# A change to a kernel

A Trainium2 kernel in raw Bass. Each change is traced through the code before it is run; then its result is given, and at the end why.

## The inputs

From the reference program:

~~~python
kernel_name = 'mk_adj_resnorm_d1_adj_r2_369131'
_drawn_inputs = setup_inputs
def setup_inputs(seed: int=0):
    np.random.seed(seed)
    _w = jnp.asarray
    def _rec_inputs():
        import jax
        import jax.numpy as jnp
        _gk = jax.random.key(seed)
        x = -9.806e-05 + 1 * jax.random.normal(jax.random.fold_in(_gk, 1), (8192, 128), jnp.float32)
        _a = jax.random.bernoulli(jax.random.fold_in(_gk, 2), 0.00195312, (8192, 8192))
        _a = jnp.logical_or(_a, jnp.swapaxes(_a, -1, -2))
        _a = jnp.logical_or(_a, jnp.eye(8192, dtype=bool))
        _af = _a.astype(jnp.float32)
        _af = _af * jax.random.uniform(jax.random.fold_in(_gk, 3), (8192, 8192), jnp.float32, 0.05, 1)
        adj = _af
        return (x, adj)
    x, adj = _rec_inputs()
    def _L0_gnn_setup():
        import jax, jax.numpy as jnp
        import numpy as np
        def _lap_mul(A, x):
            d = 1.0 / jnp.sqrt(jnp.sum(A, axis=-1))
            return d[:, None] * (A @ (d[:, None] * x))
        key = jax.random.key(seed)
        k1, k2, k3, k4, k5, k6 = jax.random.split(key, 6)
        N, D_IN, D_OUT = (2048, 128, 128)
        x = jax.random.normal(k1, (N, D_IN), dtype=jnp.float32)
        A = jax.random.uniform(k2, (N, N), dtype=jnp.float32)
        s1 = 1.0 / np.sqrt(D_IN)
        W1 = jax.random.uniform(k3, (D_IN, D_OUT), minval=-s1, maxval=s1, dtype=jnp.float32)
        b1 = jax.random.uniform(k4, (D_OUT,), minval=-s1, maxval=s1, dtype=jnp.float32)
        W2 = jax.random.uniform(k5, (D_IN, D_OUT), minval=-s1, maxval=s1, dtype=jnp.float32)
        b2 = jax.random.uniform(k6, (D_OUT,), minval=-s1, maxval=s1, dtype=jnp.float32)
        return {'x': x, 'A': A, 'W1': W1, 'b1': b1, 'W2': W2, 'b2': b2, 'sigma': 1, 'k': 4}
    _L0_gnn_all = _L0_gnn_setup()
    _L0_gnn_in = {k: v for k, v in _L0_gnn_all.items() if k in ('W1', 'b1', 'W2', 'b2')}
    del _L0_gnn_all
    return {'x': x, 'adj': adj, 'L0_gnn_W1': _L0_gnn_in['W1'], 'L0_gnn_b1': _L0_gnn_in['b1'], 'L0_gnn_W2': _L0_gnn_in['W2'], 'L0_gnn_b2': _L0_gnn_in['b2']}
def setup_inputs(seed=0):
    import zlib
    import numpy as np
    out = dict(_drawn_inputs(seed))
    spreads = {}
    factors = {}
    for name, (base, spread) in spreads.items():
        noise = np.random.default_rng([zlib.crc32(name.encode()), seed]).standard_normal(out[name].shape)
        drawn = base * np.exp(spread * noise) if base else spread * noise
        out[name] = jnp.asarray(drawn.astype(out[name].dtype))
    for name, factor in factors.items():
        out[name] = (out[name] * factor).astype(out[name].dtype)
    return out
~~~

## The kernel

This version passes the check below. Parts that the changes do not touch are left out, as marked.

~~~python
from contextlib import ExitStack
import concourse.bass as bass
from concourse import mybir
P = 128
N = 8192
D = 128
NB = N // P
SB = 1024
NS = N // SB
BS = SB // P
HP = P // 2
HSB = SB // 2
CH = 512
HB = BS // 2
RING = 3
TOPK = 4
EPS_D2 = 1e-10
EPS_LN = 1e-5
ALU = mybir.AluOpType
ACT = mybir.ActivationFunctionType
AX = mybir.AxisListType
F32 = mybir.dt.float32
# ... lines 23 to 25 left out
TILES_A = NS * NS
TILES_B = NS * (NS - 1) // 2
QB = NS * (NS + 1) // 2
QC = QB + TILES_B
def gnn_kernel(nc, at, xt, x, w12, b1, b2, out, q_dram, xw2_dram, z_dram):
    with ExitStack() as ctx:
        def sb(name, shape, dt=F32):
            return ctx.enter_context(nc.sbuf_tensor(name, shape, dt))
        def sem(name):
            return ctx.enter_context(nc.semaphore(name))
        ring_at = -(-nc.sbuf_base // 32) * 32
        ring = sb("ring", [P, RING, BS, SB])
        Y = sb("Y", [P, NB, D])
        U_at = -(-nc.sbuf_base // 32) * 32
        U = sb("U", [P, N])
# ... lines 41 to 86 left out
        S = part[:, 0, NB * TOPK:2 * NB * TOPK].rearrange("p (b k) -> p b k", k=TOPK)
        topi = part[:, 0, 2 * NB * TOPK:3 * NB * TOPK].bitcast(U32).rearrange("p (b k) -> p b k", k=TOPK)
# ... lines 89 to 92 left out
        G = gath.rearrange("p (q k d) -> p q k d", q=2, k=TOPK)
        ps = ctx.enter_context(nc.psum_tensor("ps", [P, 8, CH], F32))
        PROD, BC, SMALL = 0, 4, 6
# ... lines 96 to 146 left out
        z_staged = sem("z_staged")
        scores_done = sem("scores_done")
        max_done = sem("max_done")
        row_free = sem("row_free")
# ... lines 151 to 165 left out
        Z_OPS, SPLIT_OPS, F_OPS, LN_OPS = 8, 5, 5, 11
        SHARE = 1
        PARTS = 2 * NS - 1
        def products_before(n):
            if n >= TILES_A:
                return QB + n - TILES_A
            i, r = divmod(n, NS)
            return i * (i + 1) // 2 + max(0, r - (NS - 1 - i))
        def over(column, n):
            return column.rearrange("p (b a) -> p b a", a=1).to_broadcast([P, BS, n])
        def plain(engine):
            engine.sem_inc(passed, 1)
# ... lines 178 to 181 left out
        def _(sp):
            for dst, src in ((w12s[:, :], w12), (b1s[:, :], b1), (b2r, b2)):
                sp.dma_start(dst, src).then_inc(consts_in, 16)
            for q in range(2):
                cols = slice(q * N // 2, (q + 1) * N // 2)
                sp.dma_start(xt_all[:, cols], xt[:, cols]).then_inc(xt_in[q], 16)
            def pass_on(slot, h, turn):
                sp.wait_ge(half_sem[2 * slot + h], turn * 16 + 16)
                sp.sem_inc(half_loaded, 1)
            def load(slot, h, tile):
                sp.dma_start(ring[:, slot, h * HB:(h + 1) * HB, :],
                             at[tile, :, h * HB:(h + 1) * HB, :]).then_inc(half_sem[2 * slot + h], 16)
            tiles = [(i, r) for i in range(NS) for r in range(NS)]
            for n, (i, r) in enumerate(tiles):
                for h in range(2):
                    if n:
                        pass_on((n - 1) % RING, h, (n - 1) // RING)
                    if n >= RING:
                        sp.wait_ge(part_done, min(2 * (n - RING) + h + 1, 2 * TILES_A))
                        if products_before(n - RING + 1):
                            sp.wait_ge(w_used[h], products_before(n - RING + 1))
                    load(n % RING, h, i * NS + r)
            for h in range(2):
                pass_on((TILES_A - 1) % RING, h, (TILES_A - 1) // RING)
            def pass_quarter(k, turn):
                sp.wait_ge(quarter_sem[k], turn * 16 + 16)
                sp.sem_inc(quarter_loaded, 1)
            def load_tile(u, tile, fresh=False):
                for k in range(4):
                    if not (fresh and k < 2):
                        pass_quarter((k - 2) % 4, u + (-1 if k < 2 else 0))
                    if isinstance(u, int) and u == 0:
                        sp.wait_ge(part_done, 2 * TILES_A - 4)
                        sp.wait_ge(w_used[1], products_before(TILES_A - 2))
                    else:
                        sp.wait_ge(hi_ready, u * 4 + (k - 3))
                        sp.wait_ge(lo_ready, u * 4 + (k - 3))
                        if k == 3:
                            sp.wait_ge(lo_shared, u)
                    sp.dma_start(raw[:, 2 * k:2 * k + 2, :], at[tile, :, 2 * k:2 * k + 2, :]).then_inc(quarter_sem[k], 16)
            load_tile(0, (NS - 2) * NS, True)
            for m in range(2, NS):
                u0 = m * (m - 1) // 2
                with sp.Fori(0, m) as r:
                    load_tile(r + u0, r + (NS - 1 - m) * NS)
            for k in (2, 3):
                pass_quarter(k, TILES_B - 1)
            for h in range(2):
                sp.wait_ge(staged[h], QC)
                sp.wait_ge(y_lo_ready[h], TILES_B)
                sp.wait_ge(xw2_stored[h], NB // HB // 2 * 16)
            sp.dma_start(Y.rearrange("p (s b) d -> p s (b d)", b=HB),
                         xw2_dram.rearrange("s p c -> p s c")).then_inc(xw2_loaded, 16)
            load_tile(TILES_B, 0, True)
            sp.wait_ge(z_stored, 16 * NS)
            sp.wait_ge(z_step, Z_OPS * NS)
            z_nodes = z_dram.rearrange("(b p) (t d) -> b (p t) d", p=HP, t=2)
            def load_zi(b, q):
                sp.dma_start(zi[:, q, :], z_nodes[bass.ds(b, 1), :, :].rearrange("a p d -> (a p) d")
                             ).then_inc(zi_sem[q], 16)
            for q in range(2):
                load_zi(q, q)
            with sp.Fori(1, NB // 2) as g:
                for q in range(2):
                    sp.wait_ge(diff_done, g * 2 + (q - 1))
                    load_zi(g * 2 + q, q)
            with sp.Fori(1, NS * NS) as c:
                load_tile(c + TILES_B, c)
            for k in (2, 3):
                pass_quarter(k, TILES_B + NS * NS - 1)
        @block.tensor
        def _(pe):
            def open_sums(row):
                if not (isinstance(row, int) and row < 2):
                    pe.wait_ge(sum_kept, row - 1)
                for c in range(2):
                    pe.matmul(ps[:, (row % 2) * 2 + c, :], zeros[:, 0:P], zeros[:, :], start=True, stop=False,
                              skip_group_check=True)
            def product(q, n, row, close=False):
                for c in range(2):
                    for b in range(BS):
                        if c == 0 and b % HB == 0:
                            pe.wait_ge(half_loaded, n * 2 + (1 + b // HB))
                            pe.wait_ge(staged[b // HB], q + 1)
                        mm = pe.matmul(ps[:, (row % 2) * 2 + c, :], ystage[:, b // HB, b % HB, :],
                                       ring[:, n % RING, b, c * CH:(c + 1) * CH],
                                       start=False, stop=(b == BS - 1), skip_group_check=True)
                        if c == 1 and b % HB == HB - 1:
                            mm.then_inc(w_used[b // HB], 1)
            def product_of_parts(q, row):
                u = q - QB if isinstance(q, int) else q + (-QB)
                for k in range(4):
                    h = k // 2
                    pe.wait_ge(hi_ready, u * 4 + (k + 1))
# ... lines 276 to 281 left out
                    for c in range(2):
                        for b in (2 * k, 2 * k + 1):
                            for y, a in ((0, a_hi), (0, a_lo), (1, a_hi)):
                                mm = pe.matmul(ps[:, (row % 2) * 2 + c, :], y_parts[:, h, y, b % HB, :],
                                               a[:, b, c * CH:(c + 1) * CH],
                                               start=False, stop=(k == 3 and b == BS - 1 and y == 1),
                                               skip_group_check=True)
                    mm.then_inc(parts_used, 1)
            def close_sums(q, of_parts=True):
                if not of_parts:
                    pe.wait_ge(w_used[1], q + 1)
                else:
                    pe.wait_ge(parts_used, (q + (1 - QB)) * 4)
                pe.sem_inc(sum_done, 1)
            def spread_d(f):
                pe.wait_ge(diag_ready, f + 1)
                if f:
                    pe.wait_ge(split_step, SPLIT_OPS * f)
                for c in range(2):
                    mm = pe.matmul(ps[:, BC + c, :], ones[:, :],
                                   diag[:, c * HB:(c + 1) * HB, :].rearrange("p b i -> p (b i)"),
                                   start=True, stop=True)
                mm.then_inc(bc_done, 1)
            def squares(f):
                pe.wait_ge(zsq_ready, f + 1)
                for c in range(2):
                    mm = pe.matmul(ps[:, BC + c, :], ones[:, :], zsq[:, c * CH:(c + 1) * CH], start=True, stop=True)
                mm.then_inc(sq_done, 1)
                if f:
                    pe.wait_ge(zt_kept, f)
                for b in range(BS):
                    mm = pe.transpose(ps[:, SMALL + b // HB, (b % HB) * P:(b % HB + 1) * P],
                                      U[:, ((NS - 1 - f) * BS + b) * P:((NS - 1 - f) * BS + b + 1) * P], ident[:, :])
                mm.then_inc(zt_done, 1)
            pe.wait_ge(const_step, 5)
            pe.wait_ge(consts_in, 48)
            pe.matmul(ps[:, SMALL, 0:D], ones[0:1, :], b2r, start=True, stop=True).then_inc(b2_done, 1)
            with pe.Fori(0, NB // HB // 2) as g:
                for q in range(2):
                    pe.wait_ge(xts_ready, g * 2 + (q + 1))
                    pe.wait_ge(proj_kept, g * 4 + 2 * q)
                    for b in range(HB):
                        mm = pe.matmul(ps[:, 2 * q + b // 2, (b % 2) * 2 * D:(b % 2 + 1) * 2 * D],
                                       xts[:, q, b * P:(b + 1) * P], w12s[:, :], start=True, stop=True)
                    mm.then_inc(proj_done, 1)
            pe.wait_ge(proj_kept, 2 * NB // HB)
            pe.wait_ge(b2_kept, 1)
            for i in range(NS):
                q0 = i * (i + 1) // 2
                open_sums(i)
                if i:
                    with pe.Fori(0, i) as k:
                        product(k + q0, k + (NS * i + NS - 1 - i), i)
                pe.wait_ge(row_step, PARTS * (i + 1))
# ... lines 336 to 363 left out
            with pe.Fori(0, NB // 2) as g:
                for q in range(2):
                    pe.wait_ge(z_staged, g * 4 + (2 * q + 2))
                    for cc in range(NS):
                        pair = 2 * (cc % 4)
                        pe.wait_ge(z_lo_ready, cc + 1)
                        pe.wait_ge(folded, g * (2 * NS) + (NS * q + cc + 1))
                        for c in range(2):
# ... lines 372 to 375 left out
                            mm = pe.matmul(ps[:, pair + c, :], negsel[:, :], sqp[:, cols], start=False, stop=True)
                        mm.then_inc(scores_done, 1)
            def turn(i):
                pe.wait_ge(sum_kept, i + (2 * NS))
                pe.wait_ge(ln_step, i * LN_OPS)
                for b in range(BS):
                    mm = pe.transpose(ps[:, BC + b // HB, (b % HB) * P:(b % HB + 1) * P],
                                      acc[:, b * P:(b + 1) * P], ident[:, :])
                mm.then_inc(turned, 1)
            pe.wait_ge(folded, 4 + NS * NB)
            def row_c(i, later):
                row = i + (2 * NS - 1)
                open_sums(row)
                product_of_parts(i * NS + QC, row)
                if later:
                    turn(i - 1)
                with pe.Fori(1, NS) as r:
                    product_of_parts(i * NS + r + QC, row)
                close_sums(i * NS + (QC + NS - 1))
# ... lines 395 to 399 left out
        def _(act):
            def stage(q, j):
                for h in range(2):
                    if not (isinstance(q, int) and q == 0):
                        act.wait_ge(w_used[h], q)
                    act.activation(ystage[:, h, :, :], Y[:, bass.ds(j * BS + h * HB, HB), :],
                                   ACT.Copy).then_inc(staged[h], 1)
            def stage_scaled(q, j):
                act.wait_ge(d_ready, j + 1)
                for h in range(2):
                    if q:
                        act.wait_ge(w_used[h], q)
                    for b in range(HB):
                        blk = j * BS + h * HB + b
                        ins = act.activation(ystage[:, h, b, :], Y[:, blk, :], ACT.Copy, scale=dn[:, blk:blk + 1])
                    ins.then_inc(staged[h], 1)
                act.wait_ge(staged[1], q + 1)
                act.sem_inc(diag_staged, 1)
            def first_of_weights(q, j, h):
                act.activation(y_parts[:, h, 0, :, :], Y[:, bass.ds(j * BS + h * HB, HB), :],
                               ACT.Copy).then_inc(staged[h], 1)
            def first_of_tile(u, k):
                act.wait_ge(quarter_loaded, u * 4 + (k + 1))
                if not (isinstance(u, int) and u == 0):
                    act.wait_ge(parts_used, u * 4 + (k - 3))
                act.activation(a_hi[:, 2 * k:2 * k + 2, :], raw[:, 2 * k:2 * k + 2, :],
                               ACT.Copy).then_inc(hi_ready, 1)
            def first_parts(q, j, between=None):
                u = q - QB if isinstance(q, int) else q + (-QB)
                for h in range(2):
                    if isinstance(u, int) and u == 0:
                        act.wait_ge(w_used[h], q)
                    else:
                        act.wait_ge(parts_used, u * 4 + (2 * h - 2))
                    first_of_weights(q, j, h)
                    for k in (2 * h, 2 * h + 1):
                        first_of_tile(u, k)
                    if h == 0 and between:
                        between()
            act.wait_ge(b2_done, 1)
            act.activation(b2b[:, 0, :], ps[:, SMALL, 0:D], ACT.Copy).then_inc(b2_kept, 1)
            def feed_xt(s, q):
                act.activation(xts[:, q, :], xt_all[:, bass.ds(s * CH, CH)], ACT.Copy).then_inc(xts_ready, 1)
            for q in range(2):
                act.wait_ge(xt_in[q], 16)
            for q in range(2):
                feed_xt(q, q)
            with act.Fori(0, NB // HB // 2) as g:
                for q in range(2):
                    both = ps[:, 2 * q:2 * q + 2, :].rearrange("p c (b w d) -> p (c b) w d", w=2, d=D)
# ... lines 450 to 460 left out
            for i in range(NS):
                q0 = i * (i + 1) // 2
                if i > 1:
                    with act.Fori(1, i) as k:
                        stage(k + q0, k)
                act.wait_ge(rnat_done, i + 1)
# ... lines 467 to 474 left out
            def square(f):
                act.wait_ge(z_step, Z_OPS * (f + 1))
                if f:
                    act.wait_ge(sq_done, f)
                act.activation(zsq, U[:, (NS - 1 - f) * SB:(NS - f) * SB],
                               ACT.Square).then_inc(zsq_ready, 1)
            def store_z(f):
                act.wait_ge(zt_done, f + 1)
                if f:
                    act.wait_ge(z_stored, 16 * f)
                act.activation(z_rows.rearrange("p b d -> p (b d)"),
                               ps[:, SMALL:SMALL + 2, :].rearrange("p c i -> p (c i)"), ACT.Copy).then_inc(zt_kept, 1)
                act.wait_ge(zt_kept, f + 1)
                act.dma_start(z_dram[(NS - 1 - f) * HSB:(NS - f) * HSB, :].rearrange(
                    "(b p) (t d) -> (p t) b d", p=HP, t=2), z_rows).then_inc(z_stored, 16)
            for m in range(1, NS):
                q0 = QB + m * (m - 1) // 2
                for k in range(min(m, 3)):
                    first_parts(q0 + k, NS - m + k, (lambda: square(m - 1)) if k == 2 else None)
                if m < 3:
                    square(m - 1)
                if m > 3:
                    with act.Fori(3, m) as k:
                        first_parts(k + q0, k + (NS - m))
                store_z(m - 1)
            square(NS - 1)
            store_z(NS - 1)
            act.wait_ge(sum_kept, 2 * NS - 1)
            act.wait_ge(parts_used, 4 * TILES_B)
            for j in range(NS):
                act.activation(z_hi[:, j * SB:(j + 1) * SB], U[:, j * SB:(j + 1) * SB], ACT.Copy
                               ).then_inc(z_hi_ready, 1)
            def keep_odd(b, cc):
                act.wait_ge(scores_done, b * NS + (cc + 1))
                act.wait_ge(folded, b * NS + (cc + 1))
                act.activation(odd[:, cc % 4, :], ps[:, 2 * (cc % 4):2 * (cc % 4) + 2, :].rearrange(
                    "p c (n t) -> p (c n) t", t=2)[:, :, 1], ACT.Copy).then_inc(odd_ready, 1)
            def square_diff(b, q):
                act.wait_ge(diff_done, b + 1)
                for c in range(2 * TOPK):
                    ins = act.activation(zg[q][:, c, :], zg[q][:, c, :], ACT.Square, accum_out=cand[q][:, c:c + 1])
                ins.then_inc(diff_squared, 1)
            for b in range(2):
                for cc in range(NS):
                    keep_odd(b, cc)
            with act.Fori(1, NB // 2) as g:
                for q in range(2):
                    for cc in range(NS):
                        keep_odd(g * 2 + q, cc)
                        if cc == 5:
                            square_diff(g * 2 + (q - 2), q)
            for q in range(2):
                square_diff(NB - 2 + q, q)
            for k in range(4):
                first_of_tile(TILES_B, k)
            act.wait_ge(dist_step, 1)
            act.activation(S, topv, ACT.Sqrt).then_inc(root_done, 1)
            act.wait_ge(root_done, 1)
            act.activation(S, S, ACT.Exp, scale=-0.5).then_inc(s_ready, 1)
            act.wait_ge(deg_step, 2)
            act.activation(d2n[:, :], d2n[:, :], ACT.Sqrt).then_inc(root_done, 1)
            def keep_sums(i):
                act.wait_ge(sum_done, i + (2 * NS))
                act.wait_ge(turned, i)
                act.activation(acc.rearrange("p (c i) -> p c i", c=2),
                               ps[:, bass.ds(((i + 1) % 2) * 2, 2), :], ACT.Copy).then_inc(sum_kept, 1)
            act.wait_ge(q_ready, 1)
            for h in range(2):
                act.wait_ge(parts_used, 4 * TILES_B)
                first_of_weights(QC, 1, h)
            with act.Fori(1, NS) as r:
                act.wait_ge(q_ready, r + 1)
                first_parts(r + QC, (r + 1) % NS)
            with act.Fori(1, NS) as i:
                first_parts(i * NS + QC, (i + 1) % NS)
                keep_sums(i - 1)
                with act.Fori(1, NS) as r:
                    first_parts(i * NS + r + QC, (i + 1 + r) % NS)
            keep_sums(NS - 1)
        @block.vector
        def _(dve):
            def sum_half(n, h):
                dve.wait_ge(half_loaded, n * 2 + (h + 1))
                dve.tensor_reduce(part[:, h, :],
                                  ring[:, n % RING, h * HB:(h + 1) * HB, :].rearrange("p b i -> p i b"),
                                  AX.X, ALU.add).then_inc(part_done, 1)
            with dve.Fori(0, NS) as i:
                dve.wait_ge(row_step, i * PARTS)
                sum_half(i * NS, 0)
                dve.wait_ge(rnat_done, i)
                sum_half(i * NS, 1)
                with dve.Fori(0, NS - 1) as r:
                    for h in range(2):
                        dve.wait_ge(row_step, i * PARTS + r * 2 + (h + 1))
                        sum_half(i * NS + r + 1, h)
            dve.wait_ge(rnat_done, NS)
            dve.wait_ge(b2_done, 1)
            def second_part(u, k):
                blocks = slice(2 * k, min(2 * k + 2, BS - SHARE))
                dve.wait_ge(hi_ready, u * 4 + (k + 1))
                dve.tensor_tensor(a_lo[:, blocks, :], raw[:, blocks, :], a_hi[:, blocks, :].bitcast(F32),
                                  ALU.subtract).then_inc(lo_ready, 1)
            def second_parts(u):
                for k in range(4):
                    second_part(u, k)
            def finish(f, c, fresh):
                sup = (f * (NS - 1) + (NS - 1)) % NS
                def z_op(k, instruction):
                    instruction.then_inc(z_step, 1)
                    dve.wait_ge(z_step, f * Z_OPS + (k + 1))
# ... lines 585 to 589 left out
                else:
                    dve.wait_ge(sum_done, f + NS)
                    z_op(4 * c, dve.tensor_tensor(ztmp[:, :], u, ps[:, ((f + 1) % 2) * 2 + c, :], ALU.add))
                    if c == 1:
                        dve.sem_inc(sum_kept, 1)
                z_op(4 * c + 1, dve.tensor_tensor(ztmp[:, :], ztmp[:, :], ps[:, BC + c, :], ALU.mult))
                z_op(4 * c + 2, dve.tensor_scalar(ztmp[:, :], ztmp[:, :], b1s[:, :], None, ALU.add))
                z_op(4 * c + 3, dve.scalar_tensor_tensor(out=u, in0=ztmp[:, :], scalar=0.1, in1=ztmp[:, :],
                                                         op0=ALU.mult, op1=ALU.max))
            def split(f):
                sup = (f * (NS - 1) + (NS - 1)) % NS
# ... lines 601 to 634 left out
            dve.wait_ge(sq_done, NS)
            dve.wait_ge(parts_used, 4 * TILES_B)
            dve.wait_ge(z_stored, 16 * NS)
            dve.sem_inc(row_free, 2)
            dve.wait_ge(split_step, SPLIT_OPS * NS)
            dve.wait_ge(zt_kept, NS)
            dve.sem_inc(folded, 4)
            def fold(b, q, chunks):
                for cc in chunks:
                    dve.wait_ge(odd_ready, b * NS + (cc + 1))
                    if cc == 0:
                        dve.wait_ge(row_free, b + 1)
                    even = ps[:, 2 * (cc % 4):2 * (cc % 4) + 2, :].rearrange("p c (n t) -> p (c n) t", t=2)[:, :, 0]
                    dve.tensor_tensor(rows[q][:, cc * CH:(cc + 1) * CH], even, odd[:, cc % 4, :], ALU.max
                                      ).then_inc(folded, 1)
            def best(b, q):
                dve.wait_ge(folded, b * NS + (NS + 4))
                plain(dve)
                dve.max(top8[:, q, :], rows[q]).then_inc(max_done, 1)
            def find(b, q):
                dve.wait_ge(max_done, b + 1)
                plain(dve)
                dve.max_index(idx8[:, q, :], top8[:, q, :], rows[q]).then_inc(row_free, 1)
            def keep_pairs(b, q):
                dve.wait_ge(row_free, b + 3)
                plain(dve)
                dve.tensor_copy(pairs[:, bass.ds(b, 1), :], idx8[:, q:q + 1, 0:TOPK]).then_inc(pair_ready, 1)
                dve.tensor_copy(gidx[:, q, :], idx8[:, q, 0:TOPK]).then_inc(pair_ready, 1)
            def negate(b, q):
                dve.wait_ge(diff_squared, b + 1)
                dve.tensor_scalar(ncand[:, :], cand[q], -1.0, None, ALU.mult).then_inc(f_step, 1)
            def order(b):
                dve.wait_ge(f_step, b * F_OPS + 1)
                plain(dve)
                dve.max(best8, ncand[:, :]).then_inc(f_step, 1)
            def place(b):
                dve.wait_ge(f_step, b * F_OPS + 2)
                plain(dve)
                dve.max_index(slot8, best8, ncand[:, :]).then_inc(f_step, 1)
            def keep_nearest(b):
                dve.wait_ge(f_step, b * F_OPS + 3)
                plain(dve)
                dve.tensor_copy(topv[:, bass.ds(b, 1), :], stat[:, 2:3, 0:TOPK]).then_inc(f_step, 1)
                dve.tensor_copy(topi[:, bass.ds(b, 1), :], stat[:, 3:4, 0:TOPK].bitcast(U32)).then_inc(f_step, 1)
                dve.wait_ge(f_step, b * F_OPS + 5)
            def decide(b, q):
                negate(b, q)
                order(b)
                place(b)
                keep_nearest(b)
            fold(0, 0, range(NS))
            fold(1, 1, (0, 1))
            best(0, 0)
            fold(1, 1, (2, 3, 4))
            find(0, 0)
            keep_pairs(0, 0)
            fold(1, 1, (5, 6, 7))
            with dve.Fori(1, NB // 2) as g:
                for q in range(2):
                    b = g * 2 + q
                    fold(b, q, (0,))
                    best(b - 1, 1 - q)
                    fold(b, q, (1, 2, 3, 4))
                    find(b - 1, 1 - q)
                    fold(b, q, (5,))
                    negate(b - 2, q)
                    keep_pairs(b - 1, 1 - q)
                    order(b - 2)
                    fold(b, q, (6,))
                    place(b - 2)
                    fold(b, q, (7,))
                    keep_nearest(b - 2)
            best(NB - 1, 1)
            find(NB - 1, 1)
            keep_pairs(NB - 1, 1)
            decide(NB - 2, 0)
            decide(NB - 1, 1)
            dve.tensor_scalar(topv, topv, -1.0, EPS_D2, ALU.mult, ALU.add).then_inc(dist_step, 1)
            flat = diag.rearrange("p b i -> p (b i)")
            c_f, p_f, w_step, term = (flat[:, t * NB * TOPK:(t + 1) * NB * TOPK].rearrange("p (b k) -> p b k", k=TOPK)
                                      for t in range(4))
            node = ztmp[:, 0:NB * TOPK].rearrange("p (b k) -> p b k", k=TOPK)
            maps = [0]
            def mapped(instruction):
                instruction.then_inc(map_step, 1)
                maps[0] += 1
                dve.wait_ge(map_step, maps[0])
            dve.wait_ge(row_free, NB + 2)
            second_part(TILES_B, 0)
            mapped(dve.tensor_copy(c_f, topi))
            mapped(dve.tensor_copy(p_f, pairs))
            mapped(dve.tensor_tensor(w_step[:, :, 1:TOPK], p_f[:, :, 1:TOPK], p_f[:, :, 0:TOPK - 1], ALU.subtract))
            mapped(dve.tensor_scalar(w_step[:, :, 1:TOPK], w_step[:, :, 1:TOPK], 2.0, -2.0, ALU.mult, ALU.add))
            mapped(dve.tensor_scalar(term, p_f[:, :, 0:1].to_broadcast([P, NB, TOPK]), 2.0, None, ALU.mult))
            mapped(dve.tensor_tensor(node, term, c_f, ALU.add))
            for k in range(1, TOPK):
                mapped(dve.tensor_scalar(term, c_f, 2.0 * k, None, ALU.is_ge))
                mapped(dve.tensor_tensor(term, term, w_step[:, :, k:k + 1].to_broadcast([P, NB, TOPK]), ALU.mult))
                mapped(dve.tensor_tensor(node, node, term, ALU.add))
            mapped(dve.tensor_copy(topi, node))
            dve.wait_ge(s_ready, 1)
            dve.tensor_reduce(d2n[:, :], S, AX.X, ALU.add).then_inc(deg_step, 1)
            dve.wait_ge(deg_step, 1)
            dve.tensor_tensor(d2n[:, :], d2n[:, :], rn[:, :], ALU.add).then_inc(deg_step, 1)
            second_part(TILES_B, 1)
            dve.wait_ge(root_done, 2)
            dve.reciprocal(d2n[:, :], d2n[:, :]).then_inc(deg_step, 1)
            dve.wait_ge(deg_step, 3)
            dve.wait_ge(xw2_loaded, 16)
            for j in [*range(1, NS), 0]:
                if j in (2, 4):
                    second_part(TILES_B, 1 + j // 2)
                yj = Y[:, j * BS:(j + 1) * BS, :]
                dve.tensor_tensor(yj, yj, over(d2n[:, j * BS:(j + 1) * BS], D), ALU.mult).then_inc(q_ready, 1)
            dve.tensor_copy(gidx[:, 0, :], topi[:, 0, :]).then_inc(gidx_ready, 1)
            def weighted_sum(row, col, blk, t, n):
                dve.wait_ge(g_sem[t], n * (16 * TOPK))
                gs = gsum[:, row % 2, bass.ds(col, 1), :].rearrange("p a d -> p (a d)")
                for k in range(TOPK):
                    sk = S[:, bass.ds(blk, 1), k:k + 1].rearrange("p a k -> p (a k)")
                    if k == 0:
                        dve.tensor_scalar(gs, G[:, t, k, :], sk, None, ALU.mult).then_inc(g_step, 1)
                    else:
                        dve.wait_ge(g_step, blk * TOPK + k)
                        dve.scalar_tensor_tensor(out=gs, in0=G[:, t, k, :], scalar=sk, in1=gs,
                                                 op0=ALU.mult, op1=ALU.add).then_inc(g_step, 1)
            def pair(i, rr, first=False, between=()):
                for t in range(2):
                    blk = i * BS + rr * 2 + t
                    if not (first and t == 0):
                        second_parts(blk + TILES_B)
                    if t == 1:
                        weighted_sum(i, rr * 2, blk - 1, 0, i * HB + rr + 1)
                    elif isinstance(rr, int) and rr == 0:
                        if not first:
                            weighted_sum(i + 1, BS - 1, blk - 1, 1, i * HB)
                    else:
                        weighted_sum(i, rr * 2 - 1, blk - 1, 1, i * HB + rr)
                    if not (first and t == 0):
                        dve.wait_ge(g_step, blk * TOPK)
                    dve.tensor_copy(gidx[:, 1 - t:2 - t, :],
                                    topi[:, bass.ds((blk + 1) % NB, 1), :]).then_inc(gidx_ready, 1)
                    for step in between[t:t + 1]:
                        step(i - 1)
            def ln(i, steps):
                for n, step in steps:
                    if n:
                        dve.wait_ge(ln_step, i * LN_OPS + n)
                    step().then_inc(ln_step, 1)
            def residual(i):
                dve.wait_ge(turned, i + 1)
                ln(i, [(0, lambda: dve.tensor_tensor(obuf.rearrange("p b d -> p (b d)"),
                                                     ps[:, BC:BC + 2, :].rearrange("p c i -> p (c i)"),
                                                     gsum[:, i % 2, :, :].rearrange("p b d -> p (b d)"), ALU.add)),
                       (1, lambda: dve.tensor_tensor(obuf, obuf, over(d2n[:, bass.ds(i * BS, BS)], D), ALU.mult))])
            def add_x(i):
                dve.wait_ge(x_loaded, (i + 1) * 16)
                ln(i, [(2, lambda: dve.tensor_tensor(xin, xin, b2b[:, :, :].to_broadcast([P, BS, D]), ALU.add)),
                       (3, lambda: dve.tensor_tensor(obuf, obuf, xin, ALU.add))])
            def centre(i):
                ln(i, [(4, lambda: dve.tensor_reduce(stat[:, 0, :], obuf, AX.X, ALU.add)),
                       (5, lambda: dve.tensor_scalar(stat[:, 1, :], stat[:, 0, :], 1.0 / D, None, ALU.mult)),
                       (6, lambda: dve.tensor_tensor(obuf, obuf, over(stat[:, 1, :], D), ALU.subtract))])
            def variance(i):
                dve.wait_ge(out_stored, i * 16)
                ln(i, [(7, lambda: dve.tensor_tensor(osq, obuf, obuf, ALU.mult)),
                       (8, lambda: dve.tensor_reduce(stat[:, 2, :], osq, AX.X, ALU.add)),
                       (9, lambda: dve.tensor_scalar(stat[:, 3, :], stat[:, 2, :], 1.0 / D, EPS_LN,
                                                     ALU.mult, ALU.add))])
            def scale_row(i):
                dve.wait_ge(rstd_ready, i + 1)
                dve.wait_ge(ln_step, i * LN_OPS + (LN_OPS - 1))
                dve.tensor_tensor(osq, obuf, over(stat[:, 3, :], D), ALU.mult).then_inc(ln_step, 1)
            pair(0, 0, True)
            with dve.Fori(1, HB) as rr:
                pair(0, rr)
            with dve.Fori(1, NS) as i:
                pair(i, 0, between=(lambda _: None, residual))
                pair(i, 1, between=(add_x, centre))
                pair(i, 2, between=(variance,))
                pair(i, 3, between=(scale_row,))
            weighted_sum(NS + 1, BS - 1, NB - 1, 1, NS * HB)
            dve.wait_ge(g_step, NB * TOPK)
            for step in (residual, add_x, centre, variance, scale_row):
                step(NS - 1)
        @block.gpsimd
        def _(pool):
# ... lines 822 to 833 left out
            def make_diag(f):
                if f:
                    pool.wait_ge(bc_done, f)
                j = NS - 1 - f
                pool.tensor_tensor(diag[:, :, :],
                                   ident[:, :].rearrange("p (a i) -> p a i", a=1).to_broadcast([P, BS, P]),
                                   over(dn[:, j * BS:(j + 1) * BS], P), ALU.mult).then_inc(diag_ready, 1)
            with pool.Fori(0, NS) as i:
                def add_part(done, s, fresh, h):
                    pool.wait_ge(part_done, done)
                    if fresh:
                        plain(pool)
                        pool.tensor_copy(rsum[:, :], part[:, h, :]).then_inc(row_step, 1)
                    else:
                        pool.wait_ge(row_step, s)
                        pool.tensor_tensor(rsum[:, :], rsum[:, :], part[:, h, :], ALU.add).then_inc(row_step, 1)
                pool.wait_ge(rnat_done, i)
                add_part(i * (2 * NS) + 1, i * PARTS, True, 0)
                with pool.Fori(0, NS - 1) as r:
                    add_part(i * (2 * NS) + r * 2 + 2, i * PARTS + r * 2 + 1, False, 1)
                    add_part(i * (2 * NS) + r * 2 + 3, i * PARTS + r * 2 + 2, False, 0)
# ... lines 855 to 858 left out
                pool.wait_ge(diag_staged, i + 1)
                pool.tensor_tensor(Y[:, cols, :], Y[:, cols, :], over(dn[:, cols], D), ALU.mult).then_inc(y_ready, 1)
            pool.wait_ge(xw2_stored[0], NB // HB // 2 * 16)
            pool.wait_ge(xw2_stored[1], NB // HB // 2 * 16)
            def second_of_weights(q, j, h):
                pool.wait_ge(staged[h], q + 1)
                pool.tensor_tensor(y_parts[:, h, 1, :, :], Y[:, bass.ds(j * BS + h * HB, HB), :],
                                   y_parts[:, h, 0, :, :].bitcast(F32), ALU.subtract).then_inc(y_lo_ready[h], 1)
            def share_of_tile(u):
                pool.wait_ge(hi_ready, u * 4 + 4)
                blocks = slice(BS - SHARE, BS)
                pool.tensor_tensor(a_lo[:, blocks, :], raw[:, blocks, :], a_hi[:, blocks, :].bitcast(F32),
                                   ALU.subtract).then_inc(lo_shared, 1)
            def second_share(q, j, between=()):
                for h in range(2):
                    second_of_weights(q, j, h)
                    for gather_one in between[2 * h:2 * h + 2]:
                        gather_one()
                share_of_tile(q - QB if isinstance(q, int) else q + (-QB))
            make_diag(0)
            for m in range(1, NS):
                q0 = QB + m * (m - 1) // 2
                second_share(q0, NS - m)
                make_diag(m)
                if m > 1:
                    with pool.Fori(1, m) as k:
                        second_share(k + q0, k + (NS - m))
            pool.wait_ge(split_step, SPLIT_OPS * NS)
            def double(b, q):
                for t, v in enumerate((z_hi, z_lo)):
                    zb = v[:, bass.ds(b * P, P)].bitcast(F32)
                    pool.tensor_tensor(zst[:, q, t, :], zb, zb, ALU.add).then_inc(z_staged, 1)
            def gather_pairs(b, q, ks):
                for k in ks:
                    if k == 0:
                        pool.wait_ge(pair_ready, b * 2 + 2)
                        plain(pool)
                    pool.indirect_dma_start(zg[q][:, 2 * k:2 * k + 2, :].rearrange("p c d -> p (c d)"), None, z_dram,
                                            bass.IndirectOffsetOnAxis(ap=gidx[:, q, k:k + 1], axis=0)
                                            ).then_inc(zg_sem[q], 16)
            def difference(b, q, n):
                pool.wait_ge(zg_sem[q], n * (16 * TOPK))
                pool.wait_ge(zi_sem[q], n * 16)
                pool.tensor_tensor(zg[q], zg[q], zi[:, q:q + 1, :].to_broadcast([P, 2 * TOPK, D]), ALU.subtract
                                   ).then_inc(diff_done, 1)
            pool.wait_ge(z_lo_ready, 1)
            for q in range(2):
                double(q, q)
            pool.wait_ge(z_lo_ready, NS)
            with pool.Fori(0, NB // 2) as g:
                for q in range(2):
                    pool.wait_ge(scores_done, g * (2 * NS) + NS * (q + 1))
                    double((g * 2 + (q + 2)) % NB, q)
                    gather_pairs(g * 2 + q, q, range(TOPK))
                    difference(g * 2 + q, q, g + 1)
            def gather(i, r, t, k):
                if k == 0:
                    pool.wait_ge(gidx_ready, i * BS + r + 1)
                    plain(pool)
                pool.indirect_dma_start(G[:, t, k, :], None, q_dram,
                                        bass.IndirectOffsetOnAxis(ap=gidx[:, t, k:k + 1], axis=0)
                                        ).then_inc(g_sem[t], 16)
            def tile_and_block(i, r, t):
                second_share(i * NS + r + QC, (i + r + 1) % NS,
                             [lambda k=k: gather(i, r, t, k) for k in range(TOPK)])
            pool.wait_ge(row_free, NB + 2)
            second_share(QC, 1)
            for j0, j1, t in ((1, HB + 1, HB), (HB + 1, NS, NS - 1), (0, 1, NS)):
                pool.wait_ge(q_ready, t)
                pool.dma_start(q_dram[j0 * SB:j1 * SB, :].rearrange("(b p) d -> p b d", p=P),
                               Y[:, j0 * BS:j1 * BS, :]).then_inc(q_stored, 16)
            second_share(QC + 1, 2)
            pool.wait_ge(q_stored, 16 * 3)
            for t in range(2):
                for k in range(TOPK):
                    gather(0, t, t, k)
            def load_x(i):
                pool.wait_ge(ln_step, i * LN_OPS)
                plain(pool)
                pool.dma_start(xin, x_rows[bass.ds(i, 1), :, :, :].rearrange("i p b d -> (i p) b d")
                               ).then_inc(x_loaded, 16)
            def root(i):
                pool.wait_ge(ln_step, i * LN_OPS + (LN_OPS - 1))
                pool.tensor_tensor(stat[:, 3, :], stat[:, 3, :], mhalf[:, 0:BS], ALU.pow).then_inc(rstd_ready, 1)
            def store(i):
                pool.wait_ge(ln_step, (i + 1) * LN_OPS)
                plain(pool)
                pool.dma_start(out_rows[bass.ds(i, 1), :, :, :].rearrange("i p b d -> (i p) b d"),
                               osq).then_inc(out_stored, 16)
            load_x(0)
            with pool.Fori(1, HB) as rr:
                for t in range(2):
                    tile_and_block(0, rr * 2 + t, t)
            with pool.Fori(1, NS) as i:
                for r in range(BS):
                    tile_and_block(i, r, r % 2)
                    if r == 4:
                        root(i - 1)
                store(i - 1)
                load_x(i)
            root(NS - 1)
            store(NS - 1)
            pool.wait_ge(out_stored, 16 * NS)
def kernel(x, adj, L0_gnn_W1, L0_gnn_b1, L0_gnn_W2, L0_gnn_b2):
    import numpy as np
    import concourse.bacc as bacc
    from concourse.bass_utils import run_bass_kernel_spmd
    a = np.asarray(adj).reshape(NS, SB, NS, BS, P).transpose(0, 2, 4, 3, 1)
    tiles = np.empty((NS * NS, P, BS, SB), a.dtype)
    for i in range(NS):
        for r in range(NS):
            tiles[i * NS + r] = a[i, (i + 1 + r) % NS]
    x = np.ascontiguousarray(x)
    arrays = {
        "at": tiles,
        "xt": np.ascontiguousarray(x.T),
        "x": x,
        "w12": np.concatenate([np.asarray(L0_gnn_W1), np.asarray(L0_gnn_W2)], axis=1),
# ... lines 977 to 980 left out
    ins = [nc.dram_tensor(name, a.shape, F32, kind="ExternalInput").ap() for name, a in arrays.items()]
    out = nc.dram_tensor("out", [N, D], F32, kind="ExternalOutput").ap()
    q_dram = nc.dram_tensor("q_dram", [N, D], F32).ap()
    z_dram = nc.dram_tensor("z_dram", [N // 2, 2 * D], F32).ap()
    xw2_dram = nc.dram_tensor("xw2_dram", [NB // HB, P, HB * D], F32).ap()
# ... lines 986 to 989 left out
~~~

## The check

Each version is built for the chip and then run in the instruction-level simulator with its race detector on. The run must end, and the outputs must be finite and agree with the reference within bounds. A version can fail by a data race, a semaphore race, a deadlock, NaN or inf, wrong values, a read of memory that it has not written, or a refusal by the build. The simulator fills memory that was never written with NaN and refuses most reads of bytes that still belong to an earlier tile.

## Change 1, to the kernel above

~~~diff
--- before.py
+++ after.py
@@ -233,6 +233,8 @@
             sp.dma_start(Y.rearrange("p (s b) d -> p s (b d)", b=HB),
                          xw2_dram.rearrange("s p c -> p s c")).then_inc(xw2_loaded, 16)
             load_tile(TILES_B, 0, True)
+            for k in (2, 3):
+                pass_quarter(k, TILES_B)
             sp.wait_ge(z_stored, 16 * NS)
             sp.wait_ge(z_step, Z_OPS * NS)
             z_nodes = z_dram.rearrange("(b p) (t d) -> b (p t) d", p=HP, t=2)
@@ -245,7 +247,8 @@
                 for q in range(2):
                     sp.wait_ge(diff_done, g * 2 + (q - 1))
                     load_zi(g * 2 + q, q)
-            with sp.Fori(1, NS * NS) as c:
+            load_tile(TILES_B + 1, 1, True)
+            with sp.Fori(2, NS * NS) as c:
                 load_tile(c + TILES_B, c)
             for k in (2, 3):
                 pass_quarter(k, TILES_B + NS * NS - 1)
@@ -523,10 +526,12 @@
                         keep_odd(g * 2 + q, cc)
                         if cc == 5:
                             square_diff(g * 2 + (q - 2), q)
+            act.wait_ge(scores_done, NB * NS)
+            act.wait_ge(z_staged, 2 * NB)
+            for k in range(4):
+                first_of_tile(TILES_B, k)
             for q in range(2):
                 square_diff(NB - 2 + q, q)
-            for k in range(4):
-                first_of_tile(TILES_B, k)
             act.wait_ge(dist_step, 1)
             act.activation(S, topv, ACT.Sqrt).then_inc(root_done, 1)
             act.wait_ge(root_done, 1)
@@ -708,6 +713,8 @@
             find(NB - 1, 1)
             keep_pairs(NB - 1, 1)
             decide(NB - 2, 0)
+            dve.wait_ge(row_free, NB + 2)
+            second_parts(TILES_B)
             decide(NB - 1, 1)
             dve.tensor_scalar(topv, topv, -1.0, EPS_D2, ALU.mult, ALU.add).then_inc(dist_step, 1)
             flat = diag.rearrange("p b i -> p (b i)")
@@ -719,33 +726,31 @@
                 instruction.then_inc(map_step, 1)
                 maps[0] += 1
                 dve.wait_ge(map_step, maps[0])
-            dve.wait_ge(row_free, NB + 2)
-            second_part(TILES_B, 0)
+            def node_step(k):
+                mapped(dve.tensor_scalar(term, c_f, 2.0 * k, None, ALU.is_ge))
+                mapped(dve.tensor_tensor(term, term, w_step[:, :, k:k + 1].to_broadcast([P, NB, TOPK]), ALU.mult))
+                mapped(dve.tensor_tensor(node, node, term, ALU.add))
             mapped(dve.tensor_copy(c_f, topi))
             mapped(dve.tensor_copy(p_f, pairs))
             mapped(dve.tensor_tensor(w_step[:, :, 1:TOPK], p_f[:, :, 1:TOPK], p_f[:, :, 0:TOPK - 1], ALU.subtract))
             mapped(dve.tensor_scalar(w_step[:, :, 1:TOPK], w_step[:, :, 1:TOPK], 2.0, -2.0, ALU.mult, ALU.add))
             mapped(dve.tensor_scalar(term, p_f[:, :, 0:1].to_broadcast([P, NB, TOPK]), 2.0, None, ALU.mult))
             mapped(dve.tensor_tensor(node, term, c_f, ALU.add))
-            for k in range(1, TOPK):
-                mapped(dve.tensor_scalar(term, c_f, 2.0 * k, None, ALU.is_ge))
-                mapped(dve.tensor_tensor(term, term, w_step[:, :, k:k + 1].to_broadcast([P, NB, TOPK]), ALU.mult))
-                mapped(dve.tensor_tensor(node, node, term, ALU.add))
-            mapped(dve.tensor_copy(topi, node))
+            node_step(1)
             dve.wait_ge(s_ready, 1)
             dve.tensor_reduce(d2n[:, :], S, AX.X, ALU.add).then_inc(deg_step, 1)
             dve.wait_ge(deg_step, 1)
             dve.tensor_tensor(d2n[:, :], d2n[:, :], rn[:, :], ALU.add).then_inc(deg_step, 1)
-            second_part(TILES_B, 1)
+            node_step(2)
             dve.wait_ge(root_done, 2)
             dve.reciprocal(d2n[:, :], d2n[:, :]).then_inc(deg_step, 1)
             dve.wait_ge(deg_step, 3)
             dve.wait_ge(xw2_loaded, 16)
             for j in [*range(1, NS), 0]:
-                if j in (2, 4):
-                    second_part(TILES_B, 1 + j // 2)
                 yj = Y[:, j * BS:(j + 1) * BS, :]
                 dve.tensor_tensor(yj, yj, over(d2n[:, j * BS:(j + 1) * BS], D), ALU.mult).then_inc(q_ready, 1)
+            node_step(3)
+            mapped(dve.tensor_copy(topi, node))
             dve.tensor_copy(gidx[:, 0, :], topi[:, 0, :]).then_inc(gidx_ready, 1)
             def weighted_sum(row, col, blk, t, n):
                 dve.wait_ge(g_sem[t], n * (16 * TOPK))
@@ -905,12 +910,15 @@
             for q in range(2):
                 double(q, q)
             pool.wait_ge(z_lo_ready, NS)
-            with pool.Fori(0, NB // 2) as g:
+            with pool.Fori(0, NB // 2 - 1) as g:
                 for q in range(2):
                     pool.wait_ge(scores_done, g * (2 * NS) + NS * (q + 1))
-                    double((g * 2 + (q + 2)) % NB, q)
+                    double(g * 2 + (q + 2), q)
                     gather_pairs(g * 2 + q, q, range(TOPK))
                     difference(g * 2 + q, q, g + 1)
+            for q in range(2):
+                gather_pairs(NB - 2 + q, q, range(TOPK))
+                difference(NB - 2 + q, q, NB // 2)
             def gather(i, r, t, k):
                 if k == 0:
                     pool.wait_ge(gidx_ready, i * BS + r + 1)
@@ -929,9 +937,11 @@
                                Y[:, j0 * BS:j1 * BS, :]).then_inc(q_stored, 16)
             second_share(QC + 1, 2)
             pool.wait_ge(q_stored, 16 * 3)
-            for t in range(2):
-                for k in range(TOPK):
-                    gather(0, t, t, k)
+            for k in range(TOPK):
+                gather(0, 0, 0, k)
+            second_share(QC + 2, 3, [lambda k=k: gather(0, 1, 1, k) for k in range(TOPK)])
+            for k in range(TOPK):
+                gather(0, 2, 0, k)
             def load_x(i):
                 pool.wait_ge(ln_step, i * LN_OPS)
                 plain(pool)
@@ -946,7 +956,8 @@
                 pool.dma_start(out_rows[bass.ds(i, 1), :, :, :].rearrange("i p b d -> (i p) b d"),
                                osq).then_inc(out_stored, 16)
             load_x(0)
-            with pool.Fori(1, HB) as rr:
+            tile_and_block(0, 3, 1)
+            with pool.Fori(2, HB) as rr:
                 for t in range(2):
                     tile_and_block(0, rr * 2 + t, t)
             with pool.Fori(1, NS) as i:
~~~

### Trace

1. Hunks, in order.
   - SP: `pass_quarter(k, TILES_B)` for k=2,3 after `load_tile(TILES_B, 0, True)`; touches `quarter_sem[2..3]`, `quarter_loaded`.
   - SP: tile TILES_B+1 gets its own `load_tile(..., 1, True)`; the Fori starts at 2. Touches `raw`.
   - ACT: `first_of_tile(TILES_B, k)` moves before the last two `square_diff`, behind waits on `scores_done` and `z_staged`. Touches `a_hi`, `hi_ready`.
   - DVE: `second_parts(TILES_B)` between `decide(NB-2)` and `decide(NB-1)`. Touches `a_lo`, `lo_ready`.
   - DVE: node arithmetic is split into `node_step(1..3)`; the spread `second_part` calls disappear. Touches `diag`, `ztmp`, `topi`, `map_step`.
   - Pool: pair loop is one trip shorter with a tail. Touches `zst`, `zg`, `z_staged`.
   - Pool: gather of block 1 moves into `second_share(QC+2, 3, ...)`, block 2 follows; `tile_and_block(0,3,1)` is peeled and the Fori starts at 2. Touches `G`, `gidx`, `g_sem`.

2. SP counts. TILES_B=28. `load_tile(28,0,True)` passes quarters 0 and 1 of 28 at its k=2,3, giving `quarter_loaded` 114. The added passes wait for `quarter_sem[2]` and `[3]` at 28*16+16=464 and give 116. `load_tile(29,1,True)` skips the k<2 passes and at k=2,3 passes quarters 0,1 of 29 (118). The Fori at c=2 has u=30 and passes quarters 2,3 of u-1=29 (120). The last trip, c=63, and the tail are unchanged. Every quarter passes exactly once, and no further DMA is queued on a quarter semaphore before its wait.

3. Is `raw` overwritten early by tile 29? Quarter k waits for `hi_ready` and `lo_ready` at 116+(k-3): 113 for k=0, 116 for k=3. Pool reads block 7 of `raw`, and k=3 also waits for `lo_shared` 29, reached only after `share_of_tile(28)`. Closed by `sp.wait_ge(lo_shared, u)`.

4. Does the ACT move deadlock? ACT now needs `quarter_loaded` 116 before `square_diff(62)`. SP supplies it before the zi loads, with no dependence on ACT's tail. `scores_done` 512 needs PE chunk (63,7), which waits for `folded` 512, that is 4 plus 508 folds, so fold (63,3). The DVE trip for b=63 reaches that fold without waits on later ACT work, and its `negate(61)`, which comes after that fold, needs `diff_squared` 62, given by `square_diff(61)` after `keep_odd(63,5)`, ahead of the moved code. No cycle.

5. `z_staged`: each `double` increments twice. Before the loop 2 doubles give 4; the loop, g=0..30, runs 62 doubles for 124; total 128 = 2*NB. PE's highest wait is 31*4+4=128. ACT's wait for 128 is reachable, and the removed doubles of blocks 0 and 1 were read by no printed line. First trip doubles blocks 2,3; last, g=30, doubles 62,63 after scores of 60,61.

6. May ACT write `a_hi` while something aliased is read? The placement is in omitted lines. The visible hint is that `z_hi` is written after `parts_used` 4*TILES_B, so it probably stands over split-tile storage. Its printed readers are pool's `double`, covered by `z_staged` 128, and PE's scores (operand lines partly omitted), covered by `scores_done` 512. Whether `odd`, `zg` or `rows` shares bytes with `a_hi` cannot be read. DVE's `dve.wait_ge(row_free, NB + 2)` standing directly before its `a_lo` write in the old code suggests that `rows` lies with `a_lo`; each is 32 KiB per partition.

7. `a_lo`: DVE waits for `row_free` 66, which counts 2 plus 64 `find`s, so the last `max_index` has finished before the write. `hi_ready` 113..116 comes from ACT before its `square_diff(62)`. `decide(62)` needs `diff_squared` 63, which ACT gives next once pool delivers `diff_done` 63. `decide(63)` follows later. No cycle, and four `lo_ready` increments remain four.

8. Pool tail. The removed wait on `scores_done` protected `zst`, which the tail does not write. Does it also protect `zg[q]`? `gather_pairs(62)` waits for `pair_ready` 126; DVE issues `keep_pairs(62)` after `negate(61)`, which waits for `diff_squared` 62, so squares of block 60 in `zg[0]` are finished. `keep_pairs(63)` is also behind `negate(61)`, freeing `zg[1]`. `difference` uses n=32: `zg_sem` 2048 and `zi_sem` 512, the 32nd load per half.

9. Node arithmetic. `mapped` increments and waits in straight-line order, so the count stays consistent. `c_f`, `p_f`, `w_step`, `term` fill `diag` (1024 elements) and `node` 256 elements of `ztmp`. Can `y_parts`, `a_hi` or `a_lo` writes, now concurrent, hit them? Phase B uses `diag` and `ztmp` beside those buffers, so they coexist there. `load_x(0)`, whose `xin` location is unseen, follows `gather(0,0,0,0)`, which needs `gidx_ready` 1, issued after `node_step(3)` and the awaited `topi` copy. `acc` is written only after `sum_done` 16, later still. `d2n` keeps its `deg_step` and `root_done` waits.

10. First gathers. Block 0 needs `gidx_ready` 1. Pool then needs `staged[0]` at QC+3 for tile 30; ACT needs `parts_used` 118, hence tile 29's first two quarters. DVE runs `second_parts(29)` before any `g_sem` wait in `pair(0,0,True)`, and pool has finished share 29 in `second_share(QC+1,2)`. For h=1, `parts_used` 120 is reachable the same way. Block 1's gather needs `gidx_ready` 2, given before `second_parts(29)`. No cycle.

11. Block 2's gather overwrites `G[:,0]`. It waits for `gidx_ready` 3, issued after `weighted_sum` of block 0 waited for `g_sem[0]` 64 and after `g_step` 4. Thus reads of `G[:,0]` and of the old `gidx[:,0]` are finished. DVE next needs share-independent `hi_ready` of tile 30, then `g_sem[1]` 64, both already issued work; that yields `gidx_ready` 4 for `tile_and_block(0,3,1)`. The Fori rr=2,3 covers r=4..7 with t=r%2. Weight columns 3 and 4 match (r+1)%NS for r=2,3.

12. Forecast. Counts, turns and buffer reuse agree everywhere printed. The riskiest new access is ACT's early write of `a_hi` over scoring storage, closed by `act.wait_ge(scores_done, NB * NS)` and `act.wait_ge(z_staged, 2 * NB)`; the omitted placement of `odd` and `zg` leaves a residue. A pass is expected.

Verdict before the run: it passes the check (chance of passing: 87 in 100).

### Result

The version passed the check.

## Why change 1 passed

A near version deadlocked:

~~~text
DeadlockException: Deadlock detected!
simulate(): machine quiescent with 9 timeline(s) still parked — deadlock:
  Core 0: SP waits for DVE, DVE waits for ACT, ACT waits for SP.
  The program has branches, so an instruction said to be still to come may never run.
  Core 0: SP is stuck at I-9100 (FusedRegOps, just before kernel.py:221): lo_ready (Sem130) is 112 and must be >= 113. DVE I-6898 (TensorTensor, kernel.py:577) would add 1, but comes 9 instructions after I-6884, where DVE is stuck; 47 more instructions would add to it.
[cut]
~~~

From that version to this one:

~~~diff
--- before.py
+++ after.py
@@ -234,4 +234,6 @@
                          xw2_dram.rearrange("s p c -> p s c")).then_inc(xw2_loaded, 16)
             load_tile(TILES_B, 0, True)
+            for k in (2, 3):
+                pass_quarter(k, TILES_B)
             sp.wait_ge(z_stored, 16 * NS)
             sp.wait_ge(z_step, Z_OPS * NS)
@@ -246,5 +248,6 @@
                     sp.wait_ge(diff_done, g * 2 + (q - 1))
                     load_zi(g * 2 + q, q)
-            with sp.Fori(1, NS * NS) as c:
+            load_tile(TILES_B + 1, 1, True)
+            with sp.Fori(2, NS * NS) as c:
                 load_tile(c + TILES_B, c)
             for k in (2, 3):
~~~

The change makes ACT run all four `first_of_tile(TILES_B, k)` before `square_diff(NB - 2 + q, q)`, so `diff_squared` 63 now needs `quarter_loaded` 116. The easiest break is on SP. `load_tile(TILES_B, 0, True)` passes only quarters 0 and 1, giving 114. The added `pass_quarter(k, TILES_B)` for k=2,3 gives 116 before any wait on tile 28's parts. `load_tile(TILES_B + 1, 1, True)` then skips those two passes, so each is counted once.

The near version left them to `load_tile(c + TILES_B, c)` at c=1. There k=0 gives 115 and then waits for `lo_ready` 113, while the pass to 116 comes at k=1. The message shows SP stuck exactly there: `lo_ready` is 112 and must be at least 113. The missing increment is DVE's first `second_part(28, 0)`, behind `decide(NB - 2, 0)`. That needs `diff_squared` 63, which ACT gives only after its k=3 wait for 116. DVE and ACT are likely stuck at these two waits; the message prints only the ring SP, DVE, ACT. The rule, from code and message: a wait must not stand before the increment that its own producer needs. In the earlier kernel ACT ran the last squares first, which kept the ring open.

On a chip. No chip run of this version is shown, and a pass in the simulator leaves that open.

The trace in hindsight. The forecast was right. Step 4 decided it: `quarter_loaded` 116 is supplied before the zi loads, without ACT's tail. Step 2's counts 114, 116, 118, 120 and 464 recount correctly, as do 512 and fold (63,3) in step 4, 128 in step 5, 66 in step 7 and 118 in step 10. The trace did not spell out the ring through `lo_ready` 113 that the near version closes, and step 12 ranked buffer sharing as riskiest instead. Step 6 rested on left-out placement and a guess about `rows` and `a_lo`; step 9 also left the place of `xin` unseen. The pass settles these doubts for the simulator only.

To carry over. When a consumer's work on all quarters of a tile is moved ahead of work that another engine awaits before it produces results derived from that tile, check that the loader announces every quarter before it waits for those results. Recount the announcements when a loop trip is peeled.
